# A change to a kernel

A Trainium2 kernel in raw Bass. Each change is traced through the code before it is run; then its result is given, and at the end why.

## The inputs

The reference program's inputs, by name, type and shape:

~~~text
L0_attn_x: float32 [8, 256, 128]
L0_attn_Wqkv: float32 [128, 384]
L0_attn_bqkv: float32 [384]
L0_attn_Wout: float32 [128, 128]
L0_attn_bout: float32 [128]
L0_attn_omega: float32 [2, 16, 8, 32]
L0_attn_quad_nodes: float32 [2]
L0_attn_quad_weights: float32 [2]
L0_ffn_wqkv: float32 [2, 128, 1536]
L0_ffn_q_scale: float32 [2, 64]
L0_ffn_k_scale: float32 [2, 64]
L0_ffn_wo: float32 [2, 512, 128]
L0_ffn_ln_g: float32 [2, 128]
L0_ffn_ln_b: float32 [2, 128]
L0_ffn_w1: float32 [2, 128, 682]
L0_ffn_b1: float32 [2, 682]
L0_ffn_w2: float32 [2, 341, 128]
L0_ffn_b2: float32 [2, 128]
~~~

## The kernel

This version passes the check below. Parts that the changes do not touch are left out, as marked.

~~~python
from contextlib import ExitStack
import concourse.bass as bass
import numpy as np
from concourse import mybir
P = 128
F32 = mybir.dt.float32
BF16 = mybir.dt.bfloat16
ALU = mybir.AluOpType
ACT = mybir.ActivationFunctionType
AXX = mybir.AxisListType.X
BATCH, SEQ, CH = 8, 256, 128
TILES = BATCH * SEQ // P
UPS = SEQ // P
DEPTH = 2
# ... lines 15 to 17 left out
QUAD = 32
GROUPS = A_HEADS // (P // QUAD)
HALF = P // 2
CLIP = 20.0
HEADS, DIM, WIN = 8, 64, 64
INNER = HEADS * DIM
HP = HEADS // 2
QK_SCALE = -8.0
KEYS = 2 * WIN
VCOL = DIM + 1
MASKED = 1e30
HID = CH * 4 * 2 // 3
HCH = -(-HID // P)
HLAST = HID - (HCH - 1) * P
EPS = 1e-5
def shape_constants():
    half = np.arange(0, DIM, 2, dtype=np.float32)
# ... lines 35 to 38 left out
    power = (t - SEQ // 2) / np.float32(WIN // 2)
    scale = base[None, :] ** power[:, None]
    cos, sin = np.cos(freqs), np.sin(freqs)
    cos, sin = np.concatenate([cos, cos], 1), np.concatenate([-sin, sin], 1)
# ... lines 43 to 46 left out
    q = np.arange(WIN)[:, None] + WIN
    k = np.arange(KEYS)[None, :]
    seen = (k <= q) & (q <= k + WIN)
# ... lines 50 to 56 stand in the diff
    node = ((s[:, None] // A_M) % A_R == np.arange(A_R)[None, :]).astype(np.float32)
    return {
        "c_rot_cos": np.ascontiguousarray(rot[0]), "c_rot_sin": np.ascontiguousarray(rot[1]),
# ... lines 60 to 62 left out
def build(nc, x, Wqkv, bqkv, Wout, bout, omega, nodes, weights, wqkv, q_scale, k_scale, wo, ln_g, ln_b,
          w1, b1, w2, b2, c_rot_cos, c_rot_sin, c_masks, c_ident, c_causal, c_owner, c_node, out):
    with ExitStack() as ctx:
        def sb(name, shape, dt=F32):
            return ctx.enter_context(nc.sbuf_tensor(name, shape, dt))
        def sem(name):
            return ctx.enter_context(nc.semaphore(name))
        x1 = sb("x1", [P, TILES, CH])
        xc = sb("xc", [P, TILES, CH])
        ident = sb("ident", [P, P])
        ident_bf = sb("ident_bf", [P, P], BF16)
        causal = sb("causal", [P, P])
        owner = sb("owner", [P, A_HEADS])
# ... lines 76 to 83 stand in the diff
        a_bout = sb("a_bout", [P, CH])
        omega_rows = sb("omega_rows", [P, A_R, A_M])
        omega_pad = sb("omega_pad", [P, A_HEADS, A_FEAT])
        quad = sb("quad", [P, 2, A_R])
        quad_t = sb("quad_t", [P, 8, A_R])
# ... lines 89 to 95 stand in the diff
        st6 = sb("st6", [P, 3, UPS, 6])
        st2 = sb("st2", [P, 3, UPS, 2])
# ... lines 98 to 114 left out
        a_y = sb("a_y", [P, UPS, CH])
        b_wqkv = sb("b_wqkv", [P, 3 * INNER])
        b_wo = sb("b_wo", [P, HP, CH])
# ... lines 118 to 125 stand in the diff
        b_qk_rot = sb("b_qk_rot", [P, 2 * INNER])
# ... lines 127 to 133 stand in the diff
        b_p = sb("b_p", [P, HEADS, KEYS])
        b_pT = sb("b_pT", [P, HEADS, P])
        b_rs = sb("b_rs", [P, HEADS])
        b_o = sb("b_o", [P, HEADS, DIM])
        b_oT = sb("b_oT", [P, HP, P])
        c_w1 = sb("c_w1", [P, 2, HCH * P])
        c_w2 = sb("c_w2", [P, HCH, CH])
        c_b1 = sb("c_b1", [P, 2, HCH])
# ... lines 142 to 156 left out
        wide = [ctx.enter_context(nc.psum_tensor(f"wide{i}", [P, 1024], F32)) for i in range(3)]
        bank = [ctx.enter_context(nc.psum_tensor(f"bank{i}", [P, 512], F32)) for i in range(2)]
# ... lines 159 to 174 left out
        masks_ready = sem("masks_ready")
# ... lines 176 to 206 left out
        ay_sb = sem("ay_sb")
        xc_ready = sem("xc_ready")
# ... lines 209 to 230 stand in the diff
        pT_sb = sem("pT_sb")
        o_ps = sem("o_ps")
        o_ready = sem("o_ready")
        oT_ps = sem("oT_ps")
        oT_sb = sem("oT_sb")
        wo_ps = sem("wo_ps")
        attn_added = sem("attn_added")
# ... lines 238 to 241 left out
        fT_sb = sem("fT_sb")
# ... lines 243 to 264 left out
        PARTS = 4
        STEPS_B = TILES
        STEPS_C = BATCH
        block = ctx.enter_context(nc.Block())
        def xt(buf, b, u=0, n=1):
            return buf[:, bass.ds(b * UPS + u, n), :]
        def flat(t):
            return t.rearrange("p a c -> p (a c)")
        def one(buf, b, u):
            return flat(xt(buf, b, u))
        @block.sync
        def _(sp):
# ... lines 277 to 293 left out
            for l in range(DEPTH):
# ... lines 295 to 305 left out
                for g in range(2):
                    sp.dma_start(c_w1[:, g, 0:HID], w1[l][:, g * HID:(g + 1) * HID]).then_inc(ffn_w_loaded, 16)
                    for c in range(HCH):
                        n = P if c < HCH - 1 else HLAST
                        at = g * HID + c * P
                        sp.dma_start(c_b1[0:n, g, c:c + 1], b1[l][at:at + n].unsqueeze(1)).then_inc(ffn_w_loaded, 16)
                sp.dma_start(c_w2[:, 0:HCH - 1, :],
                             w2[l][0:(HCH - 1) * P].rearrange("(k p) n -> p k n", p=P)).then_inc(ffn_w_loaded, 16)
                sp.dma_start(c_w2[0:HLAST, HCH - 1, :], w2[l][(HCH - 1) * P:HID]).then_inc(ffn_w_loaded, 16)
                sp.dma_start(c_b2[:], b2[l].partition_broadcast(P)).then_inc(ffn_w_loaded, 16)
                sp.dma_start(c_lg[:], ln_g[l].unsqueeze(1)).then_inc(ffn_w_loaded, 16)
                sp.dma_start(c_lb[:], ln_b[l].unsqueeze(1)).then_inc(ffn_w_loaded, 16)
            ov = out.rearrange("b (u p) c -> p (b u) c", p=P)
            for f in range(PARTS):
                here = slice(f * TILES // PARTS, (f + 1) * TILES // PARTS)
                sp.wait_ge(f_ready, f + 1)
                sp.dma_start(ov[:, here, :], f_y[:, here, :]).then_inc(out_stored, 16)
            sp.wait_ge(out_stored, PARTS * 16)
# ... lines 324 to 330 stand in the diff
                shape = list(out.shape)
                G.tensor_tensor(x, x, power[:, 2:3].broadcast_to(shape), ALU.add)
                pool.drain()
                return G.tensor_tensor(out, x, power[:, 0:1].broadcast_to(shape), ALU.pow)
            def copied(out, x, b):
                if isinstance(b, int):
                    return G.tensor_tensor(out, x, power[:, 3:4].unsqueeze(2).broadcast_to(list(out.shape)), ALU.add)
                return G.tensor_copy(out, x)
# ... lines 339 to 345 stand in the diff
                inverse_root(rstd[:, at], st2[:, at, :, 1]).then_inc(a_rstd[i], 1)
# ... lines 347 to 356 left out
            G.memset(a_vz[:], 0.0).then_inc(a_zeroed, 1)
            pool.wait_ge(a_zeroed, 1)
            G.memset(a_vz[:, :, :, :, A_DIM:A_DIM + 1].rearrange("p b u h c -> p (b u h) c"), 1.0).then_inc(a_zeroed, 1)
# ... lines 360 to 366 stand in the diff
            pool.wait_ge(const_loaded, CONST_LOADS * 16)
            for l in range(DEPTH):
                for u in range(UPS):
                    at = l * UPS + u
                    G.tensor_tensor(t_cos[:, at], rot_cos[:, u], qk_scale[:, l], ALU.mult).then_inc(tables_ready, 1)
                    for half in range(2):
                        here = slice(half * DIM // 2, (half + 1) * DIM // 2)
                        there = slice((1 - half) * DIM // 2, (2 - half) * DIM // 2)
                        G.tensor_tensor(t_sin[:, at, :, here], rot_sin[:, u, :, here],
                                        qk_scale[:, l, :, there], ALU.mult).then_inc(tables_ready, 1)
            for g in range(BATCH + 2):
                if g >= 2:
                    a_rstds(0, g - 2)
                if g + 2 < BATCH:
# ... lines 381 to 427 stand in the diff
                    G.tensor_tensor(xt(xc, b, 0, UPS), c_x[:], c_b2[:].unsqueeze(1).broadcast_to([P, UPS, CH]),
                                    ALU.add).then_inc(xb_ready, 1)
# ... lines 430 to 437 left out
                pool.wait_ge(attn_added, l * STEPS_B + 3 * UPS)
# ... lines 439 to 451 left out
            for f in range(PARTS + 1):
                if f < PARTS:
                    here = slice(f * TILES // PARTS, (f + 1) * TILES // PARTS)
                    pool.wait_ge(f_var, f + 1)
                    inverse_root(f_rstd[:, here], f_st2[:, here, 1]).then_inc(f_rstd_ready, 1)
                if f >= 1:
                    here = slice((f - 1) * TILES // PARTS, f * TILES // PARTS)
# ... lines 459 to 461 left out
        def _(act):
            def copy(dst, src):
                return nc.scalar.activation(dst, src, ACT.Copy)
            def same(dst, src):
                return nc.scalar.activation(dst, src, ACT.Identity)
# ... lines 467 to 518 left out
            nc.scalar.activation(feat_ends[:], quad_t[:, 7], ACT.Exp).then_inc(feat_ends_exp, 1)
            a_qkT_out(0)
            act.wait_ge(prep_done, 1)
            a_features_exp(0)
# ... lines 523 to 599 stand in the diff
                        act.wait_ge(act_ready, m * HCH)
                    for c in range(HCH):
                        last = nc.scalar.activation(c_gelu[:, c], wide[1][:, c * SEQ:(c + 1) * SEQ], ACT.Gelu,
# ... lines 603 to 626 left out
        def _(dve):
            V = nc.vector
            def mult(out, a, b):
                return V.tensor_tensor(out, a, b, ALU.mult)
# ... lines 631 to 752 left out
            for i in range(UPS, TILES):
                x_normalised(i).then_inc(xn_ready, 1)
# ... lines 755 to 761 stand in the diff
            then(mult(omega_pad[:],
                           omega_rows[:].rearrange("p r m -> p (r m)").unsqueeze(1).broadcast_to([P, A_HEADS, A_FEAT]),
# ... lines 764 to 771 left out
            V.tensor_scalar(quad_t[:, 7, 1:2], feat_bias[:, 1:2], CLIP, None, ALU.add).then_inc(feat_bias_ready, 1)
# ... lines 773 to 776 left out
            V.tensor_copy(quad_t[:, 5], quad_t[:, 4]).then_inc(prep_done, 1)
            a_normalised(0)
            a_features_clip(0)
# ... lines 780 to 874 stand in the diff
                    stats(tiles, c_st6, c_st2, own=False).then_inc(c_var, 1)
# ... lines 876 to 879 left out
                def c_gated(m):
                    dve.wait_ge(w1_ps, m + 1)
                    dve.wait_ge(gelu_sb, m + 1)
                    for c in range(HCH):
                        V.scalar_tensor_tensor(out=c_act[:, c], in0=wide[0][:, c * SEQ:(c + 1) * SEQ],
                                               scalar=c_b1[:, 0, c:c + 1], in1=c_gelu[:, c],
                                               op0=ALU.add, op1=ALU.mult).then_inc(act_ready, 1)
# ... lines 887 to 924 left out
        def _(pe):
# ... lines 926 to 1047 left out
            x_turned(range(UPS, UPS + 8), wide[0], UPS).then_inc(xnT_all_ps, 1)
            x_turned(range(UPS + 8, TILES), wide[1], UPS + 8).then_inc(xnT_all_ps, 1)
# ... lines 1050 to 1055 left out
            pe.wait_ge(xnT_all_sb, 3)
            a_features(0)
# ... lines 1058 to 1177 stand in the diff
                        last = T.transpose(wide[2][:, 512 + u * P:512 + (u + 1) * P], c_x[:, u], ident[:])
                    last.then_inc(fT_ps, 1)
# ... lines 1180 to 1187 stand in the diff
                    for u in range(UPS):
                        last = T.transpose(bank[0][:, u * P:(u + 1) * P], c_hn[:, u], ident[:])
# ... lines 1190 to 1246 left out
        args.append(nc.dram_tensor(name, a.shape, mybir.dt.from_np(a.dtype), kind="ExternalInput").ap())
# ... lines 1248 to 1251 left out
~~~

## The check

Each version is built for the chip and then run in the instruction-level simulator with its race detector on. The run must end, and the outputs must be finite and agree with the reference within bounds. A version can fail by a data race, a semaphore race, a deadlock, NaN or inf, wrong values, a read of memory that it has not written, or a refusal by the build. The simulator fills memory that was never written with NaN and refuses most reads of bytes that still belong to an earlier tile. The race detector takes semaphore waits and drains, with what follows from them, as order. Queue order serves between TensorE's matmuls and transposes, except in the row-tile case below; on another engine it does not order a compute instruction's write after an earlier compute instruction's read, whatever the distance. It also counts as data races, when nothing orders them, two engines on one PSUM bank and 32-partition quadrant, reads included; two matmuls from different row tiles of one tiling mode into one bank and quadrant; and two Pool instructions in which different Q7 cores both read or both write the same 16 partitions, the cores being counted from each operand's start partition. A wait on an engine's compute instruction covers its earlier compute instructions. Most reads of SBUF or PSUM bytes last written under another tensor's name are refused, padding included.

## Change 1, to the kernel above

~~~diff
--- before.py
+++ after.py
@@ -50,7 +50,8 @@
     mask = np.where(seen, 0.0, MASKED)
     first = np.where(seen & (k >= WIN), 0.0, MASKED)
     swap = np.roll(np.arange(KEYS), WIN)
-    masks = np.stack([np.concatenate([first[:, swap], mask]), np.concatenate([mask[:, swap], mask])], 1)
+    masks = np.stack([np.stack([first[:, swap], mask], 1), np.stack([mask[:, swap], mask], 1)], 1)
+    masks = np.concatenate([masks, masks])
     s = np.arange(P)
     causal = (s[:, None] <= s[None, :]).astype(np.float32)
     owner = (s[:, None] // A_DIM == np.arange(A_HEADS)[None, :]).astype(np.float32)
@@ -76,8 +77,8 @@
         node_sel = sb("node_sel", [P, A_R])
         rot_cos = sb("rot_cos", [P, UPS, 2, DIM])
         rot_sin = sb("rot_sin", [P, UPS, 2, DIM])
-        masks_f = sb("masks_f", [P, 2, KEYS])
-        masks = sb("masks", [P, 2, 4, KEYS], BF16)
+        masks_f = sb("masks_f", [P, 2, 2, KEYS])
+        masks = sb("masks", [P, 2, 2, HP, KEYS], BF16)
         a_wqkv = sb("a_wqkv", [P, 3 * CH])
         a_bqkv = sb("a_bqkv", [P, 3 * CH])
         a_wout = sb("a_wout", [P, CH])
@@ -89,7 +90,7 @@
         feat_sel = sb("feat_sel", [P, 2, A_R])
         feat_bias = sb("feat_bias", [P, 2])
         feat_ends = sb("feat_ends", [P, 2])
-        power = sb("power", [P, 4])
+        power = sb("power", [P, 5])
         x_st6 = sb("x_st6", [P, TILES, 6])
         x_st2 = sb("x_st2", [P, TILES, 2])
         x_rstd = sb("x_rstd", [P, TILES])
@@ -118,8 +119,7 @@
         qk_scale = sb("qk_scale", [P, DEPTH, 2, DIM])
         t_cos = sb("t_cos", [P, DEPTH * UPS, 2, DIM])
         t_sin = sb("t_sin", [P, DEPTH * UPS, 2, DIM])
-        hT = sb("hT", [P, WIN + SEQ + 1])
-        b_x = sb("b_x", [P, CH])
+        hT = sb("hT", [P, 2, SEQ + 1])
         b_sq = sb("b_sq", [P, 2 * INNER])
         b_ss = sb("b_ss", [P, 2 * HEADS])
         b_rn = sb("b_rn", [P, 2 * HEADS])
@@ -127,7 +127,7 @@
         b_ra = sb("b_ra", [P, 2 * INNER])
         b_rb = sb("b_rb", [P, 2 * INNER])
         b_qT = sb("b_qT", [P, HP, P])
-        b_kz = sb("b_kz", [P, HP, 2, 2, UPS, WIN])
+        b_kT = sb("b_kT", [P, HP, 2 * UPS, WIN])
         b_v = sb("b_v", [P, UPS, HEADS, VCOL])
         b_vb = sb("b_vb", [P, UPS, HEADS, VCOL])
         b_mx = sb("b_mx", [P, HEADS])
@@ -209,22 +209,25 @@
         tables_ready = sem("tables_ready")
         b_ss_ready = sem("b_ss_ready")
         b_rn_ready = sem("b_rn_ready")
-        rot_a = sem("rot_a")
+        q_rot = sem("q_rot")
+        k_rot = sem("k_rot")
         rot_sum = sem("rot_sum")
         mx_ready = sem("mx_ready")
         rs_ready = sem("rs_ready")
-        bx_ready = sem("bx_ready")
         hT_ps = sem("hT_ps")
         hT_sb = sem("hT_sb")
-        qk_ps = sem("qk_ps")
-        sq_sb = sem("sq_sb")
+        q_ps = sem("q_ps")
+        k_ps = sem("k_ps")
+        sqq_sb = sem("sqq_sb")
+        sqk_sb = sem("sqk_sb")
         v_ps = sem("v_ps")
         v_sb = sem("v_sb")
         vb_sb = sem("vb_sb")
         rot_ready = sem("rot_ready")
-        qkT_ps = sem("qkT_ps")
+        qT_ps = sem("qT_ps")
+        kT_ps = sem("kT_ps")
         qT_sb = sem("qT_sb")
-        kz_sb = sem("kz_sb")
+        kT_sb = sem("kT_sb")
         s_ps = sem("s_ps")
         p_exp = sem("p_exp")
         pT_ps = sem("pT_ps")
@@ -324,7 +327,7 @@
         @block.gpsimd
         def _(pool):
             G = nc.gpsimd
-            for i, value in enumerate((-0.5, 0.5, EPS, 0.0)):
+            for i, value in enumerate((-0.5, 0.5, EPS, 0.0, 1e12)):
                 G.memset(power[:, i:i + 1], value)
             pool.drain()
             def inverse_root(out, x):
@@ -339,7 +342,7 @@
             def inverse_norm(out, x):
                 G.tensor_tensor(out, x, power[:, 0:1].broadcast_to(list(out.shape)), ALU.pow)
                 pool.drain()
-                return G.tensor_scalar(out, out, 1e12, None, ALU.min)
+                return G.tensor_tensor(out, out, power[:, 4:5].broadcast_to(list(out.shape)), ALU.min)
             def a_rstds(i, g):
                 pool.wait_ge(a_var[i], g + 1)
                 at = i * (1 + g % 2)
@@ -360,7 +363,7 @@
             x_rstds(1, slice(UPS, TILES))
             a_head_norms(0)
             a_head_norms(1)
-            for buf in (c_w1, c_w2, c_b1, hT, b_kz):
+            for buf in (c_w1, c_w2, c_b1, hT, b_kT):
                 G.memset(buf[:], 0.0).then_inc(zeroed, 1)
             for buf in (b_v, b_vb):
                 G.memset(buf[:], 1.0).then_inc(zeroed, 1)
@@ -381,47 +384,28 @@
                     a_head_norms(g + 2)
                 if g >= 2:
                     a_rstds(1, g - 2)
-            with pool.Fori(0, DEPTH) as l:
-                pool.wait_ge(xc_ready, l * STEPS_C + 1)
-                def taken(m, b, u):
-                    pool.wait_ge(hT_ps, m)
-                    copied(b_x[:].unsqueeze(1), xt(xc, b, u), b).then_inc(bx_ready, 1)
-                def head_norms(m):
+            for l in range(DEPTH):
+                def head_norms(i):
+                    m = l * STEPS_B + i
                     pool.wait_ge(b_ss_ready, m + 1)
+                    if m:
+                        pool.wait_ge(rot_ready, m)
                     inverse_norm(b_rn[:], b_ss[:]).then_inc(b_rn_ready, 1)
-                def values_beside(m, u):
                     pool.drain()
+                def values_beside(i):
+                    m, u = l * STEPS_B + i, i % UPS
                     pool.wait_ge(v_sb, m + 1)
-                    for n, (here, at) in enumerate(((slice(0, WIN), u), (slice(WIN, P), 1 - u))):
-                        if n:
-                            pool.drain()
+                    for here, at in ((slice(0, WIN), u), (slice(WIN, P), 1 - u)):
                         zero = power[here, 3:4].unsqueeze(2).broadcast_to([WIN, HEADS, DIM])
-                        last = G.tensor_tensor(b_vb[here, u, :, 0:DIM], b_v[here, at, :, 0:DIM], zero, ALU.add)
-                    last.then_inc(vb_sb, 1)
-                    pool.drain()
-                m0 = l * STEPS_B
-                copied(b_x[:].unsqueeze(1), xt(xc, 0, 0), 0).then_inc(bx_ready, 1)
-                taken(m0 + 1, 0, 1)
-                head_norms(m0)
-                values_beside(m0, 0)
-                pool.wait_ge(xc_ready, l * STEPS_C + 2)
-                taken(m0 + 2, 1, 0)
-                head_norms(m0 + 1)
-                with pool.Fori(0, BATCH - 2) as b:
-                    for u in range(UPS):
-                        m = m0 + b * UPS + u
-                        values_beside(m + 1, 1 - u)
-                        if u == 1:
-                            pool.wait_ge(xc_ready, l * STEPS_C + b + 3)
-                        taken(m + 3, b + 1 + u, 1 - u)
-                        head_norms(m + 2)
-                m2 = m0 + TILES - 4
-                values_beside(m2 + 1, 1)
-                taken(m2 + 3, BATCH - 1, 1)
-                head_norms(m2 + 2)
-                values_beside(m2 + 2, 0)
-                head_norms(m2 + 3)
-                values_beside(m2 + 3, 1)
+                        G.tensor_tensor(b_vb[here, u, :, 0:DIM], b_v[here, at, :, 0:DIM], zero, ALU.add
+                                        ).then_inc(vb_sb, 1)
+                def b_step(k):
+                    if 0 <= k - 1 < TILES:
+                        head_norms(k - 1)
+                    if 0 <= k - 2 < TILES:
+                        values_beside(k - 2)
+                for k in range(TILES + 4):
+                    b_step(k)
                 def stream_out(b):
                     copied(c_x[:], xt(xc, b, 0, UPS), b).then_inc(cx_ready, 1)
                     pool.drain()
@@ -523,77 +507,77 @@
             for g in range(BATCH + 1):
                 a_step(g)
             act.wait_ge(zeroed, B_SET)
-            with act.Fori(0, DEPTH) as l:
-                def b_shifted(m, u):
-                    act.wait_ge(hT_ps, m + 1)
-                    at = WIN + u * P
-                    copy(hT[0:64, at:at + P], bank[0][0:64, 0:P]).then_inc(hT_sb, 1)
-                    copy(hT[64:P, at + 1:at + 1 + P], bank[0][64:P, 0:P]).then_inc(hT_sb, 1)
-                def b_squares(m, parts=(0, 1)):
-                    for a in parts:
-                        here = slice(a * INNER, (a + 1) * INNER)
-                        act.wait_ge(qk_ps, m * 2 + 1 + a)
-                        nc.scalar.activation(b_sq[:, here], wide[1][:, here], ACT.Square).then_inc(sq_sb, 1)
-                def b_values(m, u):
+            for l in range(DEPTH):
+                def b_shifted(i):
+                    b, u = i // UPS % 2, i % UPS
+                    act.wait_ge(hT_ps, l * STEPS_B + i + 1)
+                    at = u * P
+                    copy(hT[0:64, b, at:at + P], wide[0][0:64, 0:P]).then_inc(hT_sb, 1)
+                    copy(hT[64:P, b, at + 1:at + 1 + P], wide[0][64:P, 0:P]).then_inc(hT_sb, 1)
+                def b_squares_q(i):
+                    m = l * STEPS_B + i
+                    act.wait_ge(q_ps, m + 1)
+                    if m:
+                        act.wait_ge(b_ss_ready, m)
+                    nc.scalar.activation(b_sq[:, 0:INNER], wide[1][:, 0:INNER], ACT.Square).then_inc(sqq_sb, 1)
+                def b_squares_k(i):
+                    act.wait_ge(k_ps, l * STEPS_B + i + 1)
+                    nc.scalar.activation(b_sq[:, INNER:2 * INNER], wide[1][:, INNER:2 * INNER],
+                                         ACT.Square).then_inc(sqk_sb, 1)
+                def b_values(i):
+                    m = l * STEPS_B + i
                     act.wait_ge(v_ps, m + 1)
-                    each = wide[2][:, 0:INNER].rearrange("p (h d) -> p h d", h=HEADS)
-                    copy(b_v[:, u, :, 0:DIM], each).then_inc(v_sb, 1)
-                def b_queries_keys(m, u):
-                    act.wait_ge(qkT_ps, m + 1)
-                    copy(b_qT[:], bank[0][:].rearrange("p (k t) -> p k t", t=P)).then_inc(qT_sb, 1)
-                    copy(b_kz[0:DIM, :, 0, :, u, :],
-                         bank[1][0:DIM].rearrange("p (k w t) -> p k w t", w=2, t=WIN)).then_inc(kz_sb, 1)
-                def b_exp(m, half):
+                    if m:
+                        act.wait_ge(vb_sb, 2 * m)
+                    each = bank[0][:].rearrange("p (h d) -> p h d", h=HEADS)
+                    copy(b_v[:, i % UPS, :, 0:DIM], each).then_inc(v_sb, 1)
+                def b_queries(i):
+                    act.wait_ge(qT_ps, l * STEPS_B + i + 1)
+                    copy(b_qT[:], wide[2][:, 512:1024].rearrange("p (k t) -> p k t", t=P)).then_inc(qT_sb, 1)
+                def b_keys(i):
+                    act.wait_ge(kT_ps, l * STEPS_B + i + 1)
+                    copy(b_kT[:, :, i % UPS::UPS, :],
+                         wide[2][:, 0:512].rearrange("p (k w t) -> p k w t", w=2, t=WIN)).then_inc(kT_sb, 1)
+                def b_exp(i, half):
                     if half == 0:
-                        act.wait_ge(mx_ready, m + 1)
-                    for h in range(half * HEADS // 2, (half + 1) * HEADS // 2):
-                        last = nc.scalar.activation(b_p[:, h], wide[0][:, h * KEYS:(h + 1) * KEYS], ACT.Exp,
+                        act.wait_ge(mx_ready, l * STEPS_B + i + 1)
+                    for h in range(half * HP, (half + 1) * HP):
+                        last = nc.scalar.activation(b_p[:, h], wide[2][:, h * KEYS:(h + 1) * KEYS], ACT.Exp,
                                                     bias=b_mx[:, h:h + 1], scale=-1.0)
                     last.then_inc(p_exp, 1)
-                def b_out_turned(m):
-                    act.wait_ge(oT_ps, m + 1)
+                def b_weights_turned(i, half):
+                    act.wait_ge(pT_ps, 2 * (l * STEPS_B + i) + half + 1)
+                    where = bank[1][:] if half else wide[0][:, 512:1024]
+                    copy(b_pT[:, half * HP:(half + 1) * HP], where.rearrange("p (h t) -> p h t", t=P)).then_inc(pT_sb, 1)
+                def b_out_turned(i):
+                    act.wait_ge(oT_ps, l * STEPS_B + i + 1)
                     copy(b_oT[:], bank[0][:].rearrange("p (k t) -> p k t", t=P)).then_inc(oT_sb, 1)
-                def b_step(m, u, back, ahead1, ahead2):
-                    if back:
-                        b_out_turned(m - 1)
-                    if ahead2:
-                        act.wait_ge(v_ps, m + 2)
-                        b_shifted(m + 2, u)
-                    b_exp(m, 0)
-                    b_exp(m, 1)
-                    if ahead1:
-                        act.wait_ge(vb_sb, m + 1)
-                        b_values(m + 1, 1 - u)
-                    if ahead2:
-                        b_squares(m + 2, (0,))
-                    for half in range(2):
-                        act.wait_ge(pT_ps, m * 2 + half + 1)
-                        heads = slice(half * HEADS // 2, (half + 1) * HEADS // 2)
-                        copy(b_pT[:, heads], wide[0][:, half * 512:half * 512 + 512].rearrange(
-                            "p (h t) -> p h t", t=P)).then_inc(pT_sb, 1)
-                    if ahead2:
-                        b_squares(m + 2, (1,))
-                    if ahead1:
-                        b_queries_keys(m + 1, 1 - u)
-                m0 = l * STEPS_B
-                b_shifted(m0, 0)
-                b_squares(m0)
-                b_values(m0, 0)
-                b_shifted(m0 + 1, 1)
-                b_squares(m0 + 1)
-                b_queries_keys(m0, 0)
-                b_step(m0, 0, False, True, True)
-                b_step(m0 + 1, 1, True, True, True)
-                with act.Fori(1, BATCH - 1) as b:
-                    for u in range(UPS):
-                        b_step(m0 + b * UPS + u, u, True, True, True)
-                b_step(m0 + TILES - 2, 0, True, True, False)
-                b_step(m0 + TILES - 1, 1, True, False, False)
-                b_out_turned(m0 + TILES - 1)
+                def b_step(k):
+                    if 0 <= k - 3 < TILES:
+                        b_weights_turned(k - 3, 0)
+                    if k < TILES:
+                        b_shifted(k)
+                    if 0 <= k - 3 < TILES:
+                        b_weights_turned(k - 3, 1)
+                    if 0 <= k - 4 < TILES:
+                        b_out_turned(k - 4)
+                    if k < TILES:
+                        b_squares_q(k)
+                    if 0 <= k - 2 < TILES:
+                        b_exp(k - 2, 0)
+                        b_exp(k - 2, 1)
+                    if k < TILES:
+                        b_squares_k(k)
+                    if 0 <= k - 1 < TILES:
+                        b_values(k - 1)
+                        b_queries(k - 1)
+                        b_keys(k - 1)
+                for k in range(TILES + 4):
+                    b_step(k)
                 def c_shifted(m):
                     act.wait_ge(fT_ps, m + 1)
-                    same(hT[0:64, WIN:WIN + SEQ], wide[2][0:64, 512:512 + SEQ]).then_inc(fT_sb, 1)
-                    same(hT[64:P, WIN + 1:WIN + 1 + SEQ], wide[2][64:P, 512:512 + SEQ]).then_inc(fT_sb, 1)
+                    same(hT[0:64, 0, 0:SEQ], wide[2][0:64, 512:512 + SEQ]).then_inc(fT_sb, 1)
+                    same(hT[64:P, 0, 1:1 + SEQ], wide[2][64:P, 512:512 + SEQ]).then_inc(fT_sb, 1)
                 def c_gelus(m, first):
                     act.wait_ge(w1_gate_ps, m + 1)
                     if not first:
@@ -755,7 +739,9 @@
             a_biased(1)
             a_squared_norms(1)
             dve.wait_ge(const_loaded, CONST_LOADS * 16)
-            V.tensor_copy(masks[:], masks_f[:].unsqueeze(2).broadcast_to([P, 2, 4, KEYS])).then_inc(masks_ready, 1)
+            V.tensor_copy(masks[:].rearrange("p a b k j -> p (a b) k j"),
+                          masks_f[:].rearrange("p a b j -> p (a b) j").unsqueeze(2).broadcast_to([P, 4, HP, KEYS])
+                          ).then_inc(masks_ready, 1)
             V.tensor_copy(ident_bf[:], ident[:]).then_inc(masks_ready, 1)
             dve.wait_ge(root_ready, 1)
             then(mult(omega_rows[:], omega_rows[:], quad_t[:, 4].unsqueeze(2).broadcast_to([P, A_R, A_M])))
@@ -780,95 +766,94 @@
             for g in range(BATCH + 3):
                 a_step(g)
             dve.wait_ge(tables_ready, TABLE_OPS)
-            with dve.Fori(0, DEPTH) as l:
-                each = "p (a h d) -> p a h d"
-                halves = "p (a h b d) -> p a h b d"
-                def table(t, u):
-                    return t[:, bass.ds(l * UPS + u, 1)].rearrange("p o a d -> p (o a) d")
-                def b_cosine(m, u, first=False, parts=(0, 1)):
-                    if not first and parts[0] == 0:
+            for l in range(DEPTH):
+                heads = "p (h d) -> p h d"
+                halves = "p (h b d) -> p h b d"
+                def b_cosine(i, a):
+                    m, at = l * STEPS_B + i, l * UPS + i % UPS
+                    if a:
+                        dve.wait_ge(sqk_sb, m + 1)
+                    elif m:
                         dve.wait_ge(rot_ready, m)
-                    for a in parts:
-                        dve.wait_ge(sq_sb, m * 2 + 1 + a)
-                        here = slice(a * INNER, (a + 1) * INNER)
-                        mult(b_ra[:, here].rearrange("p (h d) -> p h d", d=DIM),
-                             wide[1][:, here].rearrange("p (h d) -> p h d", d=DIM),
-                             table(t_cos, u)[:, a].unsqueeze(1).broadcast_to([P, HEADS, DIM])).then_inc(rot_a, 1)
-                def b_sine(m, u):
-                    src = wide[1][:].rearrange(halves, a=2, h=HEADS, b=2)
-                    dst = b_rb[:].rearrange(halves, a=2, h=HEADS, b=2)
-                    for half in range(2):
-                        sin = table(t_sin, u)[:, :, half * DIM // 2:(half + 1) * DIM // 2]
-                        mult(dst[:, :, :, half, :], src[:, :, :, 1 - half, :],
-                             sin.unsqueeze(2).broadcast_to([P, 2, HEADS, DIM // 2])).then_inc(rot_a, 1)
-                def b_squared_norms(m):
-                    V.tensor_reduce(out=b_ss[:], in_=b_sq[:].rearrange("p (h d) -> p h d", d=DIM),
+                    here = slice(a * INNER, (a + 1) * INNER)
+                    mult(b_ra[:, here].rearrange(heads, d=DIM), wide[1][:, here].rearrange(heads, d=DIM),
+                         t_cos[:, at, a].unsqueeze(1).broadcast_to([P, HEADS, DIM])).then_inc(k_rot if a else q_rot, 1)
+                def b_sine(i, a):
+                    m, at = l * STEPS_B + i, l * UPS + i % UPS
+                    if a == 0:
+                        dve.wait_ge(sqq_sb, m + 1)
+                        if m:
+                            dve.wait_ge(rot_sum, m)
+                    here = slice(a * INNER, (a + 1) * INNER)
+                    swapped = wide[1][:, here].rearrange(halves, h=HEADS, b=2)[:, :, ::-1, :]
+                    mult(b_rb[:, here].rearrange(halves, h=HEADS, b=2), swapped,
+                         t_sin[:, at, a].rearrange("p (b d) -> p b d", b=2).unsqueeze(1).broadcast_to(
+                             [P, HEADS, 2, DIM // 2])).then_inc(k_rot if a else q_rot, 1)
+                def b_squared_norms(i):
+                    m = l * STEPS_B + i
+                    dve.wait_ge(sqk_sb, m + 1)
+                    if m:
+                        dve.wait_ge(b_rn_ready, m)
+                    V.tensor_reduce(out=b_ss[:], in_=b_sq[:].rearrange(heads, d=DIM),
                                     axis=AXX, op=ALU.add).then_inc(b_ss_ready, 1)
-                def b_rotated(m):
-                    dve.wait_ge(rot_a, m * 4 + 4)
+                def b_rotated(i):
+                    m = l * STEPS_B + i
+                    dve.wait_ge(q_rot, 2 * m + 2)
+                    dve.wait_ge(k_rot, 2 * m + 2)
                     V.tensor_tensor(b_ra[:], b_ra[:], b_rb[:], ALU.add).then_inc(rot_sum, 1)
-                def b_normalised(m):
+                def b_normalised(i):
+                    m = l * STEPS_B + i
                     dve.wait_ge(rot_sum, m + 1)
                     dve.wait_ge(b_rn_ready, m + 1)
-                    mult(b_qk_rot[:].rearrange("p (h d) -> p h d", d=DIM), b_ra[:].rearrange("p (h d) -> p h d", d=DIM),
+                    if m:
+                        dve.wait_ge(kT_ps, m)
+                    mult(b_qk_rot[:].rearrange(heads, d=DIM), b_ra[:].rearrange(heads, d=DIM),
                          b_rn[:].unsqueeze(2).broadcast_to([P, 2 * HEADS, DIM])).then_inc(rot_ready, 1)
-                def b_odd_keys(m, u):
-                    dve.wait_ge(qkT_ps, m + 1)
-                    V.tensor_copy(b_kz[DIM:P, :, 1, :, u, :], bank[1][DIM:P].rearrange(
-                        "p (k w t) -> p k w t", w=2, t=WIN)).then_inc(kz_sb, 1)
-                def b_maximum(m):
+                def b_maximum(i):
+                    m = l * STEPS_B + i
                     dve.wait_ge(s_ps, m + 1)
-                    V.tensor_reduce(out=b_mx[:], in_=wide[0][:].rearrange("p (h j) -> p h j", j=KEYS),
+                    if m:
+                        dve.wait_ge(p_exp, 2 * m)
+                    V.tensor_reduce(out=b_mx[:], in_=wide[2][:].rearrange("p (h j) -> p h j", j=KEYS),
                                     axis=AXX, op=ALU.min).then_inc(mx_ready, 1)
-                def b_weighted(m):
-                    dve.wait_ge(o_ps, m + 1)
-                    o_v = wide[2][:].rearrange("p (g c) -> p g c", c=512)[:, :, 0:4 * VCOL]
-                    o_v = o_v.rearrange("p g (h d) -> p g h d", d=VCOL)
-                    rs = b_rs[:].rearrange("p (g h) -> p g h", g=2).unsqueeze(3)
+                o_v = wide[0][:].rearrange("p (g c) -> p g c", c=512)[:, :, 0:4 * VCOL].rearrange(
+                    "p g (h d) -> p g h d", d=VCOL)
+                rs = b_rs[:].rearrange("p (g h) -> p g h", g=2).unsqueeze(3)
+                def b_sums_inverted(i):
+                    dve.wait_ge(o_ps, l * STEPS_B + i + 1)
                     V.reciprocal(rs, o_v[:, :, :, DIM:VCOL]).then_inc(rs_ready, 1)
+                def b_weighted(i):
+                    m = l * STEPS_B + i
                     dve.wait_ge(rs_ready, m + 1)
+                    if m:
+                        dve.wait_ge(oT_ps, m)
                     mult(b_o[:].rearrange("p (g h) d -> p g h d", g=2), o_v[:, :, :, 0:DIM],
                          rs.broadcast_to([P, 2, HEADS // 2, DIM])).then_inc(o_ready, 1)
-                def b_added(m, b, u):
-                    dve.wait_ge(wo_ps, m + 1)
-                    V.tensor_tensor(one(xc, b, u), one(xc, b, u), bank[1][:, 0:CH],
-                                    ALU.add).then_inc(attn_added, 1)
-                def b_step(m, b, u, back, ahead1, ahead2):
-                    b_maximum(m)
-                    if ahead1:
-                        b_rotated(m + 1)
-                    if back:
-                        b_added(m - 1, b, u - 1)
-                    if ahead1:
-                        b_normalised(m + 1)
-                    if ahead2:
-                        b_cosine(m + 2, u, parts=(0,))
-                    if ahead1:
-                        b_odd_keys(m + 1, 1 - u)
-                    if ahead2:
-                        b_cosine(m + 2, u, parts=(1,))
-                        b_squared_norms(m + 2)
-                    b_weighted(m)
-                    if ahead2:
-                        b_sine(m + 2, u)
-                m0 = l * STEPS_B
-                b_cosine(m0, 0, first=True)
-                b_squared_norms(m0)
-                b_sine(m0, 0)
-                b_rotated(m0)
-                b_normalised(m0)
-                b_odd_keys(m0, 0)
-                b_cosine(m0 + 1, 1)
-                b_squared_norms(m0 + 1)
-                b_sine(m0 + 1, 1)
-                b_step(m0, 0, 0, False, True, True)
-                b_step(m0 + 1, 0, 1, True, True, True)
-                with dve.Fori(1, BATCH - 1) as b:
-                    for u in range(UPS):
-                        b_step(m0 + b * UPS + u, b, u, True, True, True)
-                b_step(m0 + TILES - 2, BATCH - 1, 0, True, True, False)
-                b_step(m0 + TILES - 1, BATCH - 1, 1, True, False, False)
-                b_added(m0 + TILES - 1, BATCH - 1, 1)
+                def b_added(i):
+                    dve.wait_ge(wo_ps, l * STEPS_B + i + 1)
+                    V.tensor_tensor(xc[:, i], xc[:, i], bank[1][:, 0:CH], ALU.add).then_inc(attn_added, 1)
+                def b_step(k):
+                    if 0 <= k - 1 < TILES:
+                        b_cosine(k - 1, 0)
+                        b_cosine(k - 1, 1)
+                        b_sine(k - 1, 1)
+                    if 0 <= k - 2 < TILES:
+                        b_maximum(k - 2)
+                    if 0 <= k - 1 < TILES:
+                        b_rotated(k - 1)
+                    if 0 <= k - 3 < TILES:
+                        b_sums_inverted(k - 3)
+                    if 0 <= k - 1 < TILES:
+                        b_normalised(k - 1)
+                    if 0 <= k - 3 < TILES:
+                        b_weighted(k - 3)
+                    if 0 <= k - 4 < TILES:
+                        b_added(k - 4)
+                    if k < TILES:
+                        b_sine(k, 0)
+                        b_squared_norms(k)
+                for k in range(TILES + 4):
+                    b_step(k)
                 tiles = [bank[1][:, u * CH:(u + 1) * CH] for u in range(UPS)]
                 def c_stats(m):
                     dve.wait_ge(fh_ps, m + 1)
@@ -1058,120 +1043,133 @@
             for g in range(BATCH + 2):
                 a_step(g)
             pe.wait_ge(masks_ready, 2)
-            with pe.Fori(0, DEPTH) as l:
-                def b_stream(m):
-                    pe.wait_ge(bx_ready, m + 1)
-                    T.transpose(bank[0][:, 0:P], b_x[:], ident[:]).then_inc(hT_ps, 1)
-                def b_qk(m, u, first=False):
-                    pe.wait_ge(hT_sb, m * 2 + 2)
-                    if not first:
-                        pe.wait_ge(rot_a, m * 4)
-                    at = WIN + u * P
-                    for a in range(2):
-                        T.matmul(wide[1][:, a * INNER:(a + 1) * INNER], hT[:, at:at + P],
-                                 b_wqkv[:, a * INNER:(a + 1) * INNER], start=True, stop=True).then_inc(qk_ps, 1)
-                def b_values(u):
-                    at = WIN + u * P
-                    T.matmul(wide[2][:, 0:INNER], hT[:, at:at + P], b_wqkv[:, 2 * INNER:3 * INNER],
-                             start=True, stop=True).then_inc(v_ps, 1)
-                def b_turn(m):
+            for l in range(DEPTH):
+                def b_input_turned(i):
+                    m = l * STEPS_B + i
+                    pe.wait_ge(xc_ready, l * STEPS_C + i // UPS + 1)
+                    if i >= 4:
+                        pe.wait_ge(o_ready, m - 3)
+                    T.transpose(wide[0][:, 0:P], xc[:, i], ident[:]).then_inc(hT_ps, 1)
+                def b_project(i, a, out):
+                    at = i % UPS * P
+                    return T.matmul(out, hT[:, i // UPS % 2, at:at + P], b_wqkv[:, a * INNER:(a + 1) * INNER],
+                                    start=True, stop=True)
+                def b_queries(i):
+                    m = l * STEPS_B + i
+                    pe.wait_ge(hT_sb, 2 * m + 2)
+                    if i:
+                        pe.wait_ge(q_rot, 2 * m)
+                    b_project(i, 0, wide[1][:, 0:INNER]).then_inc(q_ps, 1)
+                def b_keys(i):
+                    if i:
+                        pe.wait_ge(k_rot, 2 * (l * STEPS_B + i))
+                    b_project(i, 1, wide[1][:, INNER:2 * INNER]).then_inc(k_ps, 1)
+                def b_values(i):
+                    if 0 < i < 3:
+                        pe.wait_ge(v_sb, l * STEPS_B + i)
+                    b_project(i, 2, bank[0][:]).then_inc(v_ps, 1)
+                def b_turn(i, a, out):
+                    for c in range(HP):
+                        at = a * INNER + c * P
+                        last = T.transpose(out[:, c * P:(c + 1) * P], b_qk_rot[:, at:at + P], ident[:])
+                    return last
+                def b_turned(i):
+                    m = l * STEPS_B + i
                     pe.wait_ge(rot_ready, m + 1)
-                    for c in range(2 * HP):
-                        last = T.transpose(bank[c // HP][:, c % HP * P:(c % HP + 1) * P],
-                                           b_qk_rot[:, c * P:(c + 1) * P], ident[:])
-                    last.then_inc(qkT_ps, 1)
-                def b_masks(u, half):
+                    if i:
+                        pe.wait_ge(p_exp, 2 * m)
+                    elif l:
+                        pe.wait_ge(xc_ready, (l + 1) * STEPS_C)
+                    b_turn(i, 0, wide[2][:, 512:1024]).then_inc(qT_ps, 1)
+                    b_turn(i, 1, wide[2][:, 0:512]).then_inc(kT_ps, 1)
+                def b_masks(u):
                     kind = 0 if u == 0 else 1
-                    T.matmul(wide[0][:, half * 512:half * 512 + 512], ident_bf[:],
-                             masks[:, kind].rearrange("p h j -> p (h j)"), start=True, stop=False)
-                def b_scores(u):
+                    for w in range(2):
+                        for r in range(2):
+                            rows = slice(r * DIM, (r + 1) * DIM)
+                            T.matmul(wide[2][w * WIN:(w + 1) * WIN, r * 512:(r + 1) * 512], ident_bf[rows, rows],
+                                     masks[rows, kind, w].rearrange("p k j -> p (k j)"), start=True, stop=False)
+                def b_scores(i):
+                    m, u = l * STEPS_B + i, i % UPS
+                    pe.wait_ge(qT_sb, m + 1)
+                    pe.wait_ge(kT_sb, m + 1)
+                    b_masks(u)
                     for k in range(HP):
-                        out_k = wide[0][:, k * 2 * KEYS:(k + 1) * 2 * KEYS]
-                        out_k = out_k.rearrange("p (h c t) -> p h c t", h=2, t=WIN)
-                        for c in range(2):
-                            for w in range(2):
-                                keys = b_kz[:, k, :, c, 1 - u if c > w else u, :]
-                                last = T.matmul(out_k[w * WIN:(w + 1) * WIN, :, c, :],
-                                                b_qT[:, k, w * WIN:(w + 1) * WIN], keys,
-                                                start=False, stop=k % 2 == 1 and c == 1)
+                        for w in range(2):
+                            slots = slice(u, u + 2 * UPS - 1, UPS) if w else slice(u, 4 - u, 3 - 2 * u)
+                            for r in range(2):
+                                rows = slice(r * DIM, (r + 1) * DIM)
+                                at = r * 512 + k * KEYS
+                                last = T.matmul(wide[2][w * WIN:(w + 1) * WIN, at:at + KEYS],
+                                                b_qT[rows, k, w * WIN:(w + 1) * WIN], b_kT[rows, k, slots, :],
+                                                start=False, stop=k == HP - 1)
                     last.then_inc(s_ps, 1)
-                def b_queries_keys_out(m):
-                    pe.wait_ge(qT_sb, m + 1)
-                    pe.wait_ge(kz_sb, m * 2 + 2)
-                def b_out_turn(m):
+                def b_weights_turned(i, half):
+                    m = l * STEPS_B + i
+                    pe.wait_ge(p_exp, 2 * m + half + 1)
+                    if half == 0 and i:
+                        pe.wait_ge(o_ready, m)
+                    if half and i >= 2:
+                        pe.wait_ge(attn_added, m - 1)
+                    elif half and l == 0 and i == 0:
+                        pe.wait_ge(ay_sb, BATCH)
+                    where = bank[1][:] if half else wide[0][:, 512:1024]
+                    for n in range(HP):
+                        last = T.transpose(where[:, n * P:(n + 1) * P], b_p[:, half * HP + n], ident[:])
+                    last.then_inc(pT_ps, 1)
+                def b_weighted(i, r):
+                    m, u = l * STEPS_B + i, i % UPS
+                    if r == 0:
+                        pe.wait_ge(vb_sb, 2 * m + 2)
+                    pe.wait_ge(pT_sb, 2 * m + r + 1)
+                    for k in range(HP):
+                        h = 2 * k + r
+                        at = h // 4 * 512 + h % 4 * VCOL
+                        for w in range(2):
+                            last = T.matmul(wide[0][w * WIN:(w + 1) * WIN, at:at + VCOL],
+                                            b_pT[:, r * HP + k, w * WIN:(w + 1) * WIN],
+                                            (b_vb, b_v)[w][:, u, h, :], start=True, stop=True)
+                    if r:
+                        last.then_inc(o_ps, 1)
+                def b_out_turn(i):
+                    m = l * STEPS_B + i
                     pe.wait_ge(o_ready, m + 1)
+                    pe.wait_ge(v_sb, l * STEPS_B + min(i + 3, TILES))
                     for k in range(HP):
                         last = T.transpose(bank[0][:, k * P:(k + 1) * P],
                                            b_o[:, 2 * k:2 * k + 2].rearrange("p h d -> p (h d)"), ident[:])
                     last.then_inc(oT_ps, 1)
-                def b_out(m):
+                def b_out(i):
+                    pe.wait_ge(oT_sb, l * STEPS_B + i + 1)
                     for k in range(HP):
                         last = T.matmul(bank[1][:, 0:CH], b_oT[:, k], b_wo[:, k], start=k == 0, stop=k == HP - 1)
                     last.then_inc(wo_ps, 1)
-                def b_step(m, u, back, ahead1, ahead2):
-                    if back:
-                        b_out_turn(m - 1)
-                    if ahead1:
-                        b_values(1 - u)
-                    if back:
-                        pe.wait_ge(oT_sb, m)
-                    if ahead2:
-                        b_stream(m + 2)
-                    if back:
-                        b_out(m - 1)
-                    if ahead2:
-                        b_qk(m + 2, u)
-                    for half in range(2):
-                        pe.wait_ge(p_exp, m * 2 + 1 + half)
-                        for h in range(half * HEADS // 2, (half + 1) * HEADS // 2):
-                            last = T.transpose(wide[0][:, h * P:(h + 1) * P], b_p[:, h], ident[:])
-                        last.then_inc(pT_ps, 1)
-                    if ahead1:
-                        if back:
-                            pe.wait_ge(attn_added, m)
-                        b_turn(m + 1)
-                        pe.wait_ge(pT_sb, m * 2 + 1)
-                        b_masks(1 - u, 0)
-                    pe.wait_ge(pT_sb, m * 2 + 2)
-                    if ahead1:
-                        pe.wait_ge(v_sb, m + 2)
-                    pe.wait_ge(vb_sb, m + 1)
-                    for h in range(HEADS):
-                        for w in range(2):
-                            at = h // 4 * 512 + h % 4 * VCOL
-                            last = T.matmul(wide[2][w * WIN:(w + 1) * WIN, at:at + VCOL],
-                                            b_pT[:, h, w * WIN:(w + 1) * WIN], (b_vb, b_v)[w][:, u, h, :],
-                                            start=True, stop=True)
-                    last.then_inc(o_ps, 1)
-                    if ahead1:
-                        b_masks(1 - u, 1)
-                        b_queries_keys_out(m + 1)
-                        b_scores(1 - u)
-                m0 = l * STEPS_B
+                def b_step(k):
+                    if k < TILES:
+                        b_input_turned(k)
+                    if 0 <= k - 3 < TILES:
+                        b_weights_turned(k - 3, 1)
+                    if 0 <= k - 4 < TILES:
+                        b_out_turn(k - 4)
+                    if 0 <= k - 2 < TILES:
+                        b_scores(k - 2)
+                    if k < TILES:
+                        b_queries(k)
+                    if 0 <= k - 3 < TILES:
+                        b_weighted(k - 3, 0)
+                        b_weighted(k - 3, 1)
+                    if 0 <= k - 4 < TILES:
+                        b_out(k - 4)
+                    if k < TILES:
+                        b_keys(k)
+                    if 0 <= k - 1 < TILES:
+                        b_values(k - 1)
+                        b_turned(k - 1)
+                    if 0 <= k - 2 < TILES:
+                        b_weights_turned(k - 2, 0)
                 pe.wait_ge(attn_w_loaded, (l + 1) * (ATTN_LOADS * 16))
-                b_stream(m0)
-                b_qk(m0, 0, first=True)
-                pe.wait_ge(xc_ready, (l + 1) * STEPS_C)
-                b_values(0)
-                b_stream(m0 + 1)
-                b_qk(m0 + 1, 1)
-                pe.wait_ge(hT_sb, m0 * 2 + 4)
-                b_turn(m0)
-                for half in range(2):
-                    b_masks(0, half)
-                b_queries_keys_out(m0)
-                b_scores(0)
-                pe.wait_ge(v_sb, m0 + 1)
-                b_step(m0, 0, False, True, True)
-                b_step(m0 + 1, 1, True, True, True)
-                with pe.Fori(1, BATCH - 1) as b:
-                    for u in range(UPS):
-                        b_step(m0 + b * UPS + u, u, True, True, True)
-                b_step(m0 + TILES - 2, 0, True, True, False)
-                b_step(m0 + TILES - 1, 1, True, False, False)
-                b_out_turn(m0 + TILES - 1)
-                pe.wait_ge(oT_sb, m0 + TILES)
-                b_out(m0 + TILES - 1)
+                for k in range(TILES + 4):
+                    b_step(k)
                 def c_stream(m):
                     pe.wait_ge(cx_ready, m + 1)
                     for u in range(UPS):
@@ -1180,8 +1178,8 @@
                 def c_back(m):
                     pe.wait_ge(fT_sb, m * 2 + 2)
                     for u in range(UPS):
-                        at = WIN + u * P
-                        last = T.transpose(bank[1][:, u * P:(u + 1) * P], hT[:, at:at + P], ident[:])
+                        at = u * P
+                        last = T.transpose(bank[1][:, u * P:(u + 1) * P], hT[:, 0, at:at + P], ident[:])
                     last.then_inc(fh_ps, 1)
                 def c_normed(m):
                     pe.wait_ge(fhn_ready, (m + 1) * UPS)
~~~

### Trace

1. The diff, in order.
- Host masks become [128, kind, w, 128], the 64 rows stored twice. `masks_f`, `masks` and `b_kT` change shape, and `power` gains a fifth column.
- `hT` becomes [P, 2, 257], `b_x` goes, and the q/k semaphores are split.
- Pool: the min becomes `tensor_tensor`. Fori loops become Python loops. `values_beside` gives two increments and loses its inner and trailing drains; `head_norms` gains a wait and ends with the drain.
- ACT, DVE and PE: phase B becomes a skewed `b_step(k)`, k = 0..19. wide[0] holds input turn, half-0 weights and outputs. wide[1] holds q/k. wide[2] holds turned q/k and scores. bank[0] holds v and oT. bank[1] holds half-1 weights and wo.
- Scores use K=64 row tiles. `hT` indices in phase C move.

2. Masks. `np.stack([first[:, swap], mask], 1)` is [64,2,128]. Stacked over kinds and concatenated it is [128,2,2,128], matching `masks_f`. The widening copy views both sides as [P,4,HP,128]. `ident_bf[rows, rows]` times `masks[rows, kind, w]` delivers row q to partition w*64+q. The two copies of the rows serve r=0 and r=1 alike.

3. Do the key slots match the masks? `b_keys` writes `i % UPS::UPS`, so slot u+2w holds chunk w of tile u. For w=1 the slots are u and u+2: previous, then current, unswapped mask. For w=0, u=0 they are 0 and 3 (current, previous); for u=1 they are 1 and 2 (current, previous). Both suit the swapped mask. At u=0 slot 3 is masked; at i=0, l=0 it holds zero from the memset of `b_kT`. Values agree.

4. Do row tiles collide? Masks and scores of row tile r go to `r * 512`, so r=0 writes one bank of wide[2] and r=1 the other. The mask matmul with `start=True` covers all 512 columns of the bank for w's two quadrants, and later ones accumulate. w=0 and w=1 are disjoint quadrants, so neither clears the other's bits; the Trainium skill's PSUM page makes the zero region bank by written quadrants. Closed.

5. Head order. `b_p[:, h]` is in r*HP+k order, the turns keep it, and `b_weighted` reads `b_pT[:, r * HP + k]` with h = 2k+r. Outputs and `b_rs` are in true head order. `b_vb` has the current chunk below and the previous above, fitting w=0.

6. PSUM reuse at k=8.
- `b_input_turned(8)` waits o_ready 5, so DVE has left wide[0] for tile 4; the outputs of tile 5 are written later, in this same step.
- `b_queries(8)` waits hT_sb 18, so ACT has finished bank 0 before `b_weighted(5)` writes it. pT_sb 11 frees the other bank.
- `b_weights_turned(6, 0)` waits o_ready 6, which covers tile 5.
- `b_weights_turned(5,1)` waits attn_added 4, covering `b_out(3)`. `b_out(4)` comes after pT_sb 12.
- bank[0]: `b_out_turn(4)` waits v_sb 7, covering v of tile 6; `b_values(7)` follows the oT_sb wait of `b_out(4)`.
- wide[2]: `b_turned(7)` waits p_exp 14, the exps of tile 6, and those follow its maximum. All closed.

7. Deadlock at k=8? PE scores(6) needs kT_sb 7 from ACT step 7. DVE maximum(6) follows cosine(7), which needs sqk_sb 8 from ACT step 7. Normalised(7) needs b_rn_ready 8, and Pool's head_norms(7) needs b_ss_ready 8 from DVE step 7 and rot_ready 7. ACT squares_q(8) needs q_ps 9, before which PE needs q_rot 16, given in DVE steps 7 and 8. At k=19 only oT, wo and the addition remain, with inputs from step 18. No cycle appears.

8. Layer edge. For l=1, i=0, wide[2] waits xc_ready 16. wide[1] is written after hT_sb, which ACT gives after its own phase C reads. Part of the phase C code is left out, so no fault can be read there.

9. Pool operands. `power[:, 4:5]` is memset to 1e12 in the extended loop and drained before use. Pow, drain, min is ordered, and the drain after min orders it before `values_beside`.

10. Within `values_beside` the slices are 0:64 and 64:128. Counted from the start partition, both run on cores 0..3: the first on partitions 0..63, the second on 64..127. They share no partitions, so the removed inner drain leaves no core conflict between them.

11. What follows the second slice? Pool step k ends with `values_beside(k-2)`, and step k+1 begins with `head_norms(k)`. Its first instruction is the full-width pow on `b_rn`, `b_ss` and `power`. There cores 4..7 handle partitions 64..127, while the slice has cores 0..3 reading `b_v` and `power` there and writing `b_vb`. Different cores both read and both write the same 16 partitions. The old text had `last.then_inc(vb_sb, 1)` then `pool.drain()`; that drain is gone, and the drain in `head_norms` comes after the pow. The Trainium skill's GPSIMD page says consecutive Pool instructions are no barrier between cores.

12. Does a wait close it? Take k=8: values_beside(6) gives vb_sb 14, and head_norms(8) waits b_ss_ready 9 and rot_ready 8.
- b_ss_ready 9 comes from DVE step 8, needing sqk_sb 9 from ACT step 8. ACT's latest vb_sb wait before it is in b_values(6), `vb_sb >= 12`. b_values(7), which waits 14, comes after squares_k(8).
- PE b_keys(8) follows b_weighted(5), which waits vb_sb 12. The wait for 14 is in b_weighted(6), step 9.
- `b_out_turn(4)` waits v_sb 7, that is b_values(6), again vb_sb 12.
- rot_ready 8 is b_normalised(7), needing b_rn_ready 8, issued by Pool before values_beside(6).
No chain reaches vb_sb 14. At the first occurrence, values_beside(0) ends step 2 and head_norms(2) opens step 3; vb_sb 2 is awaited by ACT b_values(1), after squares_k(2), and by PE b_weighted(0), step 3. It is open there too.

13. Weighing. Layout, PSUM reuse and progress hold. The uncovered pair is the upper-half Pool copy and the next full-width pow, unordered in every steady step. By the stated rule on Q7 cores this should be reported as a data race, before any wrong value matters. Some doubt remains over how the detector matches the two footprints.

Verdict before the run: it fails with a data race (chance of passing: 20 in 100).

### Result

The version was refused by the build.

~~~text
AssertionError: tensor_tensor on nc.gpsimd: min with in0 dt.float32, in1 dt.float32 and out dt.float32 has no Pool-engine datapath: with a floating-point out the Pool engine runs only pow, or add, subtract and mult on floating-point inputs (neuron-cc: NCC_IBIR766 "the Pool engine only supports pow/add/subtract/mult for float TensorTensor", or NCC_IXCG966 / NCC_IXCG083 when in0 is a 32- or 64-bit integer); use nc.vector.tensor_tensor
  line 327, in build: @block.gpsimd
  line 364, in _: a_head_norms(0)
  line 352, in a_head_norms: inverse_norm(a_rn[:, b % 2], a_ss[:, b % 2]).then_inc(a_rn_ready, 1)
  line 345, in inverse_norm: return G.tensor_tensor(out, out, power[:, 4:5].broadcast_to(list(out.shape)), ALU.min)
~~~

## Trying a fix

The build refuses the float32 `tensor_tensor` with `ALU.min` in `inverse_norm`: with a floating-point out, Pool runs only pow, add, subtract and mult in that form. The frames run from `a_head_norms(0)` at line 364 to line 345, so the first call already stops the build. Change 1 set this off by replacing `tensor_scalar(out, out, 1e12, None, ALU.min)`; step 9 checked only memset and order. A repair that stays on Pool must supply the same cap in a form that Pool accepts. The old line does, and stays in the helper that phase B's `head_norms` shares. No other printed Pool `tensor_tensor` uses `min`. The build stopped before step 11's pair could be tested: the upper slice of `values_beside` and the next pow. For that pair the removed trailing `pool.drain()` can return.

~~~diff
--- before.py
+++ after.py
@@ -343,5 +343,5 @@
                 G.tensor_tensor(out, x, power[:, 0:1].broadcast_to(list(out.shape)), ALU.pow)
                 pool.drain()
-                return G.tensor_tensor(out, out, power[:, 4:5].broadcast_to(list(out.shape)), ALU.min)
+                return G.tensor_scalar(out, out, 1e12, None, ALU.min)
             def a_rstds(i, g):
                 pool.wait_ge(a_var[i], g + 1)
@@ -400,4 +400,5 @@
                         G.tensor_tensor(b_vb[here, u, :, 0:DIM], b_v[here, at, :, 0:DIM], zero, ALU.add
                                         ).then_inc(vb_sb, 1)
+                    pool.drain()
                 def b_step(k):
                     if 0 <= k - 1 < TILES:
~~~

The restored `tensor_scalar` built in the passing kernel, with the same operands and the same drain before it. The added drain orders both slices of `values_beside` before the next full-width pow, and changes no semaphore count. The unused fifth column of `power` is harmless. The risk lies in what the refusal hid: the reversed slice in `b_sine`, row tiles, and `wide[0]` at the edge from phase A, whose code is partly left out. Passing is somewhat more likely than not. Chance of passing: 66 in 100.

The patched version failed with a data race.

~~~text
PsumBankConflict: PSUM bank conflict (core 0): PE WRITE(bank1) and the earlier DVE READ(bank1) both use PSUM bank 7, partitions 0-31, and nothing orders them: the earlier instruction is DVE instruction #513 and engine PE is only synchronized with DVE instructions through #512. Two engines may not access one 2048-byte PSUM bank within the same 32-partition quadrant at the same time, reads included and whether or not their bytes overlap (here partitions 0-127 on DVE and 0-127 on PE): the bank is one single-ported RAM per partition and the hardware does not arbitrate. On trn2 the NEFF runs to completion and NRT reports TRAINIUM_NC_ERROR_TYPE_PSUM_COLLISION (NRT_EXEC_COMPLETED_WITH_ERR, code 1004), a colliding read can return corrupted data and a colliding Activation or DVE write is mostly dropped; measured for every pairing of a PE write, an Activation read or write and a DVE read or write in one block, clean across quadrants and across banks. Order the two with a semaphore wait, or put them on different banks. (neuron-cc's scheduler fences such pairs, in a pass concourse does not run; 
~~~

### A second try, on top of the first

The first refusal is gone; a fault it hid now shows. PE writes `bank1` while DVE read #513 is unordered; PE is synchronized only through #512. The message is cut after the compiler remark. By the code, the write is `b_out(15)` at k=19. Earlier `b_out(i)` calls follow `b_weights_turned(i + 1, 1)`, which waits for `b_added(i - 1)` once i is 1 or more. At k=19, k - 3 is 16, so that call is skipped. `b_out(15)` has only `o_ready`, `v_sb` and `oT_sb`, none reaching past `b_weighted(15)`; change 1 puts `b_added(14)` just after it, matching adjacent numbers 512 and 513. The old step added tile 14 before weighting 15. The last `b_out` can itself wait for `attn_added` of tile 14; reordering DVE would disturb every step.

~~~diff
--- before.py
+++ after.py
@@ -1143,4 +1143,6 @@
                 def b_out(i):
                     pe.wait_ge(oT_sb, l * STEPS_B + i + 1)
+                    if i == TILES - 1:
+                        pe.wait_ge(attn_added, l * STEPS_B + i)
                     for k in range(HP):
                         last = T.matmul(bank[1][:, 0:CH], b_oT[:, k], b_wo[:, k], start=k == 0, stop=k == HP - 1)
~~~

The wait for 15, or 31 in the second layer, covers `b_added(14)` before `bank[1]` is overwritten. It cannot block: tile 14's addition needs only `wo_ps` from k=18, and the next increment follows this `b_out`. By this reading, nearly all of phase B in the first layer has already run without a report. What remains is the entry to phase C, with left-out lines, the layer edge and the values, so passing is likely but not certain. Chance of passing: 77 in 100.

The patched version passed the check.

The run confirms that both reported faults are gone under the check; the patched version was not run on a chip. The drain in `values_beside` closes step 11's pair, but no run tested it alone. It gives up the overlap of the upper slice with the next pow. The fifth `power` column and its 1e12 memset are dead and could go. "needs only `wo_ps` from k=18" is false: `b_added(14)` also queues behind `b_weighted(15)`, which needs `o_ps`.

## Why change 1 failed

The first rule comes from the build's message: a Pool `tensor_tensor` with a floating-point out takes only pow, or add, subtract and mult on floating-point inputs. Before the change, the `tensor_scalar` form of the clamp protected the line.

The second rule is the check's, and the Trainium skill's PSUM page gives it for the chip: two engines on one bank and quadrant need an order, reads included. Before the change, the `o_ready` wait ahead of the last `b_out` covered the addition of tile 14 too, because DVE issued that addition first.

On a chip. The build refuses this version, so no program exists and nothing reaches a chip.

The trace in hindsight. Step 9 missed the first fault. It checked that 1e12 was written and that "Pow, drain, min is ordered", but not whether `min` is legal in the new form. The diff line prints the engine, the operation and the form. `sb` defaults to F32, and the printed lines of `power` and `b_rn` name no other dtype, so for phase B's call the dtype was visible too.

Step 6 traced PSUM reuse at k=8 alone and closed it there. Step 7 looked at k=19 only for progress. Neither asked which waits disappear when `b_step` skips the half-1 weights turn of a tile that does not exist. Step 13's statement that PSUM reuse holds is therefore false: at k=19 `b_out(15)` writes `bank[1]` with nothing to order it after `b_added(14)`.

Steps 11 and 12 named a third fault, and their counts recheck: `values_beside(6)` ends at vb_sb 14, and the chains before `head_norms(8)` reach only 12. By the rule on Q7 cores, that pair is unordered in the version as changed. No run tested it: the first stopped at the build, and both tries carried the added drain. The forecast of a data race was therefore neither confirmed nor refuted for that pair; the race that a run reported was the one on `bank1`.

To carry over. When a Pool `tensor_scalar` is rewritten as `tensor_tensor`, check the ALU operation again for the new form and dtype: by the message, with a floating-point out it takes only pow, or add, subtract and mult on floating-point inputs. In a skewed pipeline, trace the last steps as well as a middle one: a skipped stage takes its waits with it, and a later stage may have relied on them.
